# A change to a kernel

A Trainium2 kernel in Tile for eight cores. Each change is traced through the code before it is run; then its result is given, and at the end why.

## The inputs

From the reference program:

~~~python
kernel_name = 'mk_conv_seq_d2_conv_nchw512_r4_034d18'
~~~

The reference program's inputs, by name, type and shape, before any split over the cores:

~~~text
x: bfloat16 [32, 128, 32, 32]
L0_conv_W_theta: bfloat16 [64, 128]
L0_conv_b_theta: bfloat16 [64]
L0_conv_W_phi: bfloat16 [64, 128]
L0_conv_b_phi: bfloat16 [64]
L0_conv_W_fuse: bfloat16 [128, 128]
L0_conv_b_fuse: bfloat16 [128]
L1_conv_gn_w: bfloat16 [128]
L1_conv_gn_b: bfloat16 [128]
L1_conv_q_w: bfloat16 [128, 128]
L1_conv_q_b: bfloat16 [128]
L1_conv_k_w: bfloat16 [128, 128]
L1_conv_k_b: bfloat16 [128]
L1_conv_v_w: bfloat16 [128, 128]
L1_conv_v_b: bfloat16 [128]
L1_conv_p_w: bfloat16 [128, 128]
L1_conv_p_b: bfloat16 [128]
~~~

## The kernel

This version passes the check below.

~~~python
import numpy as np
import concourse.bass as bass
import concourse.tile as tile
from concourse import mybir
from concourse.libnrt import get_dma_mask_from_physical
from concourse.replica_groups import logical_to_physical_core_id
BF = mybir.dt.bfloat16
F32 = mybir.dt.float32
ALU = mybir.AluOpType
ACTF = mybir.ActivationFunctionType
ET = mybir.EngineType
N_CORES = 8
NIMG = 4
C = 128
HW = 1024
NK = HW // 128
EPS = 1e-5
GROUPS = [(0, 3), (3, 3), (6, 2)]
NHALF = 3
LAST_GROUPS = [(0, 2), (2, 2), (4, 1), (5, 1), (6, 1), (7, 1)]
CHUNKS = {3: 2, 2: 4, 1: 8}
def steps_of(groups):
    return [(g, k, CHUNKS[n]) for g, (_, n) in enumerate(groups) for k in range(0, NK, CHUNKS[n])]
SUM_LO, SUM_HI = 2.0 ** -80, 2.0 ** 80
def input_shard_spec():
    return {"x": (("core_a", "core_b", "hbm"), None, None, None)}
def kernel(tc: tile.TileContext, ins: dict, outs: list) -> None:
    nc = tc.nc
    x = ins["x"]
    out = outs[0]
    xv = x.rearrange("n c h w -> n c (h w)")
    ov = out.rearrange("n c h w -> c n (h w)")
    with (
        tc.tile_pool(name="const", bufs=1) as cp,
        tc.tile_pool(name="xp", bufs=1) as xp,
        tc.tile_pool(name="work", bufs=2) as wp,
        tc.tile_pool(name="pp", bufs=4) as pp,
        tc.tile_pool(name="small", bufs=4) as sp,
        tc.psum_pool(name="ps_s", bufs=2) as ps_s,
        tc.psum_pool(name="ps_o", bufs=2) as ps_o,
        tc.psum_pool(name="ps_m", bufs=2) as ps_m,
    ):
        xs = [xp.tile([C, HW], BF, name=f"x{i}") for i in range(NIMG)]
        def ld(eng, name, shape, src):
            t = cp.tile(shape, BF, name=name)
            eng.dma_start(out=t[:], in_=src)
            return t
        col = lambda ap: ap.rearrange("(p o) -> p o", o=1)
        w_th = ld(nc.sync, "w_th", [64, C], ins["L0_conv_W_theta"][:, :])
        w_ph = ld(nc.sync, "w_ph", [64, C], ins["L0_conv_W_phi"][:, :])
        nc.sync.dma_start(out=xs[0][:, 0:512], in_=xv[0][:, 0:512])
        w_fu = ld(nc.sync, "w_fu", [C, C], ins["L0_conv_W_fuse"][:, :])
        nc.sync.dma_start(out=xs[0][:, 512:HW], in_=xv[0][:, 512:HW])
        warm = cp.tile([C, 512], BF, name="warm")
        nc.vector.memset(warm[:], 0.0)
        ident = cp.tile([C, C], BF, name="ident")
        nc.vector.memset(ident[:], 1.0)
        nc.gpsimd.affine_select(out=ident[:], in_=ident[:], compare_op=ALU.is_equal, fill=0.0,
                                base=0, pattern=[[-1, C]], channel_multiplier=1)
        b_th = ld(nc.gpsimd, "b_th", [64, 1], col(ins["L0_conv_b_theta"]))
        b_fu = ld(nc.gpsimd, "b_fu", [C, 1], col(ins["L0_conv_b_fuse"]))
        nc.sync.dma_start(out=xs[1][:], in_=xv[1])
        w_q = ld(nc.sync, "w_q", [C, C], ins["L1_conv_q_w"][:, :])
        w_k = ld(nc.sync, "w_k", [C, C], ins["L1_conv_k_w"][:, :])
        w_v = ld(nc.sync, "w_v", [C, C], ins["L1_conv_v_w"][:, :])
        w_p = ld(nc.sync, "w_p", [C, C], ins["L1_conv_p_w"][:, :])
        gn_w = ld(nc.gpsimd, "gn_w", [C, 1], col(ins["L1_conv_gn_w"]))
        gn_b = ld(nc.gpsimd, "gn_b", [C, 1], col(ins["L1_conv_gn_b"]))
        q_b = ld(nc.gpsimd, "q_b", [C, 1], col(ins["L1_conv_q_b"]))
        v_b = ld(nc.gpsimd, "v_b", [C, 1], col(ins["L1_conv_v_b"]))
        p_b = ld(nc.gpsimd, "p_b", [C, 1], col(ins["L1_conv_p_b"]))
        for i in range(2, NIMG):
            nc.sync.dma_start(out=xs[i][:], in_=xv[i])
        gmat = cp.tile([C, C // 4, 4], F32, name="gmat")
        nc.vector.memset(gmat[:], 0.25)
        nc.gpsimd.affine_select(out=gmat[:], in_=gmat[:], compare_op=ALU.is_ge, fill=0.0,
                                base=0, pattern=[[-4, C // 4], [0, 4]], channel_multiplier=1)
        nc.gpsimd.affine_select(out=gmat[:], in_=gmat[:], compare_op=ALU.is_ge, fill=0.0,
                                base=3, pattern=[[4, C // 4], [0, 4]], channel_multiplier=-1)
        vts = []
        for i in range(3):
            vt = cp.tile([C, NK, C + 1], BF, name=f"vt{i}")
            nc.vector.memset(vt[:, :, C:C + 1], 1.0)
            vts.append(vt)
        ones = cp.tile([C, 1], BF, name="ones")
        nc.vector.memset(ones[:], 1.0)
        mhalf = cp.tile([C, 1], F32, name="mhalf")
        nc.vector.memset(mhalf[:], -0.5)
        gnw_f = cp.tile([C, 1], F32, name="gnw_f")
        gnb_f = cp.tile([C, 1], F32, name="gnb_f")
        bfu_f = cp.tile([C, 1], F32, name="bfu_f")
        def mm(o, l, r, start=True, stop=True, **k):
            return nc.tensor.matmul(o, l, r, start=start, stop=stop, **k)
        def misc(shape, dt=F32):
            return ps_m.tile(shape, dt, name="misc")
        wps = ps_o.tile([C, 512], F32, name="o")
        def busy(n):
            for _ in range(n):
                mm(wps[:, 0:256], warm[:, 0:C], warm[:, 0:256])
        def combined(wl, wr, nm):
            ps = misc([C, C])
            mm(ps[:], wl[:], wr[:])
            t = cp.tile([C, C], BF, name=nm)
            nc.vector.tensor_copy(out=t[:], in_=ps[:])
            return t
        def combined_bias(w, b, nm, add=None):
            ps = misc([C, 1])
            mm(ps[:], w[:], b[:])
            t = cp.tile([C, 1], F32, name=nm)
            if add is None:
                nc.vector.tensor_copy(out=t[:], in_=ps[:])
            else:
                nc.vector.tensor_tensor(out=t[:], in0=ps[:], in1=add[:], op=ALU.add)
            return t
        def transposed(w, nm):
            ps = misc([C, C], BF)
            nc.tensor.transpose(ps[:], w[:], ident[:])
            t = cp.tile([C, C], BF, name=nm)
            nc.vector.tensor_copy(out=t[:], in_=ps[:])
            return t
        L0 = {}
        L1 = {}
        def l1_weights():
            for d, b in ((bfu_f, b_fu), (gnw_f, gn_w), (gnb_f, gn_b)):
                nc.gpsimd.tensor_copy(out=d[:], in_=b[:])
            L1.update(at=combined(w_q, w_k, "at1"), scale=float(C) ** -0.5)
            yield
            L1.update(ab=combined_bias(w_k, q_b, "ab1"))
            wpT = transposed(w_p, "wpT")
            yield
            L1.update(wv=combined(w_v, wpT, "wv1"), bo=combined_bias(wpT, v_b, "bo1", add=p_b))
            yield
        vcnt = [0]
        recips = cp.tile([C, 2 * NIMG, NK], F32, name="recips")
        class Unit:
            def __init__(self, L, layer, i):
                self.L, self.layer, self.i = L, layer, i
                self.groups = LAST_GROUPS if layer == 1 and i == NIMG - 1 else GROUPS
                self.steps = steps_of(self.groups)
                self.vt = vts[vcnt[0] % 3]
                self.n = vcnt[0]
                vcnt[0] += 1
                self.S, self.P, self.O = {}, {}, {}
            def begin(self, src, resid, res):
                self.src, self.resid, self.res = src, resid, res
                self.y = wp.tile([C, HW], BF, name="y", bufs=2)
                self.on = wp.tile([C, NK, C], BF, name="on", bufs=2)
            def prep_y(self, g):
                q0, n = GROUPS[g]
                sl = slice(q0 * 128, (q0 + n) * 128)
                ps = misc([C, n * 128])
                mm(ps[:], self.L["at"][:], self.src[:, sl])
                nc.vector.tensor_scalar(out=self.y[:, sl], in0=ps[:],
                                        scalar1=self.L["ab"][:, 0:1], scalar2=None, op0=ALU.add)
            def prep_v(self, h):
                ps = misc([C, 4, C])
                for j in range(4):
                    k = 4 * h + j
                    mm(ps[:, j, :], self.src[:, k * 128:(k + 1) * 128], self.L["wv"][:])
                nc.vector.tensor_copy(out=self.vt[:, 4 * h:4 * h + 4, 0:C], in_=ps[:])
            def first_y(self):
                w, e = 256, GROUPS[0][1] * 128
                s0, s1 = (ps_s.tile([C, 2, 512], F32, name="s") for _ in range(2))
                mm(s0[:, 0, 0:w], self.L["at"][:], self.src[:, 0:w])
                mm(s1[:, 0, 0:e - w], self.L["at"][:], self.src[:, w:e])
                nc.scalar.activation(self.y[:, 0:w], s0[:, 0, 0:w], ACTF.Identity, bias=self.L["ab"][:, 0:1])
                nc.vector.tensor_scalar(out=self.y[:, w:e], in0=s1[:, 0, 0:e - w],
                                        scalar1=self.L["ab"][:, 0:1], scalar2=None, op0=ALU.add)
            def first_v(self, h):
                ps = misc([C, 2, C])
                for j in range(2):
                    k = 2 * h + j
                    mm(ps[:, j, :], self.src[:, k * 128:(k + 1) * 128], self.L["wv"][:])
                nc.vector.tensor_copy(out=self.vt[:, 2 * h:2 * h + 2, 0:C], in_=ps[:])
            def first_scores(self):
                w = GROUPS[0][1] * 128
                p = pp.tile([C, 2, w], BF, name="p")
                for k in range(2):
                    s = ps_s.tile([C, 2, 512], F32, name="s")[:, 0, 0:w] if k else ps_o.tile([C, w], F32, name="o")[:]
                    mm(s, self.src[:, k * 128:(k + 1) * 128], self.y[:, 0:w])
                    nc.scalar.activation(p[:, k], s, ACTF.Exp, scale=self.L["scale"])
                    self.first_v(k)
                self.P[0] = p
            def scores(self, st):
                g, k0, kn = self.steps[st]
                q0, n = self.groups[g]
                w = n * 128
                s = ps_s.tile([C, 2, 512], F32, name="s")
                for j in range(kn):
                    k = k0 + j
                    o = s[:, j // (kn // 2), (j % (kn // 2)) * w:(j % (kn // 2) + 1) * w]
                    mm(o, self.src[:, k * 128:(k + 1) * 128], self.y[:, q0 * 128:q0 * 128 + w])
                p = pp.tile([C, kn, w], BF, name="p")
                sv = s[:, :, 0:w] if kn == 2 else s[:].rearrange("p a (b w) -> p (a b) w", w=w)
                nc.scalar.activation(p[:], sv, ACTF.Exp, scale=self.L["scale"])
                self.P[st] = p
            def av(self, st, within=None):
                g, k0, kn = self.steps[st]
                q0, n = self.groups[g]
                if k0 == 0:
                    self.O[g] = ps_o.tile([C, n, C + 1], F32, name="o")
                p, o = self.P.pop(st), self.O[g]
                for j in range(kn):
                    k = k0 + j
                    for q in range(n):
                        mm(o[:, q, :], p[:, j, q * 128:(q + 1) * 128], self.vt[:, k, :],
                           start=(k == 0 and q == 0), stop=(k == NK - 1), skip_group_check=True)
                    if within and j == kn * 3 // 4 - 1:
                        within()
                if k0 + kn == NK:
                    self.norm(g)
            def last(self, st, late):
                g, k0, kn = self.steps[st]
                p = self.P.pop(st)
                s = ps_s.tile([C, 2, 512], F32, name="s")
                self.O[g] = o = s[:, 0:1, 0:C + 1]
                for k in range(kn):
                    mm(o[:, 0, :], p[:, k, :], self.vt[:, k, :], start=(k == 0), stop=(k == kn - 1))
                    if k == 1:
                        late()
                self.norm(g)
            def norm(self, g):
                q0, n = self.groups[g]
                o = self.O.pop(g)
                r = recips[:, self.n, q0:q0 + n]
                nc.vector.reciprocal(out=r, in_=o[:, :, C])
                if self.groups is LAST_GROUPS and g >= len(self.groups) - 2:
                    nc.scalar.activation(self.on[:, q0, :], o[:, 0, 0:C], ACTF.Identity, scale=r)
                    return
                nc.vector.tensor_tensor(
                    out=self.on[:, q0:q0 + n, :], in0=o[:, :, 0:C],
                    in1=r.unsqueeze(2).to_broadcast([C, n, C]), op=ALU.mult)
            def post(self, g):
                q0, n = self.groups[g]
                sl = slice(q0 * 128, (q0 + n) * 128)
                t = misc([C, n * 128], BF)
                for q in range(n):
                    nc.tensor.transpose(t[:, q * 128:(q + 1) * 128], self.on[:, q0 + q, :], ident[:])
                nc.vector.scalar_tensor_tensor(
                    out=self.res(g), in0=t[:], scalar=self.L["bo"][:, 0:1], in1=self.resid[:, sl],
                    op0=ALU.add, op1=ALU.add)
                if self.layer == 0:
                    if g == 0:
                        self.st = sp.tile([C, len(self.groups), 6], F32, name="st")
                    nc.vector.bn_stats(out=self.st[:, g, :], in_=self.res(g))
        def group_norm(x1, st):
            mv = sp.tile([C, 2], F32, name="mv")
            nc.vector.bn_aggr(out=mv[:], in_=st[:])
            nc.vector.scalar_tensor_tensor(out=mv[:, 1:2], in0=mv[:, 0:1], scalar=mv[:, 0:1],
                                           in1=mv[:, 1:2], op0=ALU.mult, op1=ALU.add)
            yield
            ps = misc([C, 2])
            mm(ps[:], gmat[:].rearrange("p a b -> p (a b)"), mv[:])
            yield
            g = sp.tile([C, 2], F32, name="g")
            nc.vector.tensor_copy(out=g[:], in_=ps[:])
            nv = sp.tile([C, 1], F32, name="nv")
            nc.vector.scalar_tensor_tensor(out=nv[:], in0=g[:, 0:1], scalar=g[:, 0:1],
                                           in1=g[:, 1:2], op0=ALU.mult, op1=ALU.subtract)
            rs = sp.tile([C, 1], F32, name="rs")
            nc.vector.tensor_scalar(out=nv[:], in0=nv[:], scalar1=0.0, scalar2=-1.0,
                                    op0=ALU.min, op1=ALU.mult)
            nc.vector.tensor_scalar(out=nv[:], in0=nv[:], scalar1=EPS, scalar2=None, op0=ALU.add)
            nc.gpsimd.tensor_tensor(out=rs[:], in0=nv[:], in1=mhalf[:], op=ALU.pow)
            yield
            a = sp.tile([C, 1], F32, name="a")
            nc.vector.tensor_tensor(out=a[:], in0=rs[:], in1=gnw_f[:], op=ALU.mult)
            nb = sp.tile([C, 1], F32, name="nb")
            nc.vector.scalar_tensor_tensor(out=nb[:], in0=g[:, 0:1], scalar=a[:, 0:1],
                                           in1=gnb_f[:], op0=ALU.mult, op1=ALU.subtract)
            h = wp.tile([C, HW], BF, name="h")
            nc.vector.tensor_scalar(out=h[:], in0=x1[:], scalar1=a[:, 0:1], scalar2=nb[:, 0:1],
                                    op0=ALU.mult, op1=ALU.subtract)
            yield h
        x1s = [xp.tile([C, HW], BF, name=f"x1_{i}") for i in range(NIMG)]
        WHOLE = NIMG - 2
        PIECES = [(i, 0, HW) for i in range(WHOLE)]
        PIECES += [(NIMG - 2, q0 * 128, n * 128) for q0, n in GROUPS]
        PIECES += [(NIMG - 1, q0 * 128, 256) for q0 in range(0, NK, 2)]
        HALVED = range(len(PIECES) - NHALF, len(PIECES))
        gather = [xp.tile([C, N_CORES, w], BF, name=f"ga{j}") for j, (_, _, w) in enumerate(PIECES)]
        flag = cp.tile([1, 1], F32, name="flag")
        flags = cp.tile([1, N_CORES, 1], F32, name="flags")
        def check_sums():
            f = sp.tile([C, 2 * NIMG * NK], F32, name="f")
            ok = sp.tile([C, 2 * NIMG * NK], BF, name="ok")
            rv = recips[:].rearrange("p u q -> p (u q)")
            nc.vector.tensor_scalar(out=f[:], in0=rv, scalar1=1.0 / SUM_HI, scalar2=None, op0=ALU.is_ge)
            nc.vector.scalar_tensor_tensor(out=ok[:], in0=rv, scalar=1.0 / SUM_LO, in1=f[:],
                                           op0=ALU.is_le, op1=ALU.mult)
            return ok
        def count(ok):
            ps = misc([1, 2 * NIMG * NK])
            mm(ps[:], ones[:], ok[:])
            nc.vector.tensor_reduce(out=flag[:], in_=ps[:], op=ALU.min, axis=mybir.AxisListType.X)
        with tc.manual_schedule(engines={ET.PE, ET.DVE, ET.Activation, ET.Pool}), \
             tc.collective(replica_groups=[list(range(N_CORES))],
                           shared_outs=[g[:] for g in gather] + [flags[:]], sems=len(PIECES) + NHALF + 2) as cc:
            FAR = {p: len(PIECES) + j for j, p in enumerate(HALVED)}
            LOCAL, FLAG = len(PIECES) + NHALF, len(PIECES) + NHALF + 1
            LATE = len(PIECES) - 2
            def part(t):
                return lambda g: t[:, GROUPS[g][0] * 128:(GROUPS[g][0] + GROUPS[g][1]) * 128]
            def own(u):
                def at(g):
                    q0, n = u.groups[g]
                    for piece, (pi, c0, w) in enumerate(PIECES):
                        if pi == u.i and c0 <= q0 * 128 < c0 + w:
                            return gather[piece][:, 0, q0 * 128 - c0:(q0 + n) * 128 - c0]
                return at
            def send(piece):
                now = piece < LATE
                for arm in tc.SwitchCoreId([ET.Pool, ET.SP] if now else [ET.Pool]):
                    rank, base, dst, masks = routes(arm)
                    if rank == 0:
                        cc.wait_entry_barrier(synchronizes=[gather[piece][:, 1:8, :]])
                        if now:
                            store(piece, masks)
                    else:
                        far = rank >= 4 and piece in FAR
                        cc.remote_dma(gather[piece][:, rank, :], gather[piece][:, 0, :],
                                      remote_sem=cc.sems[FAR[piece] if far else piece],
                                      pid=dst % 8, routing_id=arm.pa.rid,
                                      dma_engine_mask=masks[rank], local_sem=cc.sems[LOCAL])
            def routes(arm):
                rank = arm.logical % 8
                base = arm.logical - rank
                node = arm.pa.node_id
                dst = logical_to_physical_core_id(base, node)
                masks = {r: get_dma_mask_from_physical(logical_to_physical_core_id(base + r, node), dst)
                         for r in range(1, 8)}
                return rank, base, dst, masks
            def store(piece, masks):
                i, c0, w = PIECES[piece]
                halves = [(piece, 0, 4), (FAR[piece], 4, 8)] if piece in FAR else [(piece, 0, 8)]
                for sem, r0, r1 in halves:
                    first = max(r0, 1)
                    total = sum(masks[r].bit_count() for r in range(first, r1))
                    cc.wait_inc(cc.sems[sem], total, acquire=[gather[piece][:, first:r1, :]])
                    nc.sync.dma_start(out=ov.rearrange("c (r i) f -> c r i f", r=8)[:, r0:r1, i, c0:c0 + w],
                                      in_=gather[piece][:, r0:r1, :])
            def finish():
                for arm in tc.SwitchCoreId([ET.Pool, ET.SP]):
                    rank, base, dst, masks = routes(arm)
                    if rank == 0:
                        for piece in range(LATE, len(PIECES)):
                            store(piece, masks)
                    else:
                        cc.wait_inc(cc.sems[LOCAL], len(PIECES) * masks[rank].bit_count(),
                                    acquire_for_writing=[g[:, 0, :] for g in gather], block_collective=True)
            def deliver(u, g):
                q0, n = u.groups[g]
                for piece, (pi, c0, w) in enumerate(PIECES):
                    if pi == u.i and c0 <= q0 * 128 < c0 + w:
                        if (q0 + n) * 128 == c0 + w:
                            send(piece)
            order = [(0, 0), (0, 1), (1, 0), (0, 2), (1, 1), (0, 3), (1, 2), (1, 3)]
            l0 = {}
            def begin(u, h=None):
                if u.layer == 0:
                    u.begin(xs[u.i], xs[u.i], part(x1s[u.i]))
                    l0[u.i] = u
                else:
                    u.begin(h, x1s[u.i], own(u))
            gns = {}
            def norm(u, k):
                if k == 0:
                    gns[u.i] = group_norm(x1s[u.i], l0[u.i].st)
                h = next(gns[u.i])
                if k == 3:
                    begin(u, h)
            def plan(n):
                at, after = ({st: [] for st in range(len(units[n].steps))} for _ in range(2))
                u = units[n]
                if n == 0:
                    w = l1_weights()
                    for st in (2, 3, 4):
                        at[st].append(lambda: next(w))
                else:
                    at[0].append(lambda: u.prep_v(1))
                    at[2 if n in (1, 6, 7) else 3].append(lambda: u.prep_y(2))
                if n + 1 < len(units):
                    nx = units[n + 1]
                    if nx.layer == 0:
                        at[5].append(lambda: begin(nx))
                    elif nx.i in gns:
                        for st, k in ((0, 1), (1, 2), (2, 3)):
                            at[st].append(lambda k=k: norm(nx, k))
                    else:
                        after[1].append(lambda: norm(nx, 0))
                        for st, k in ((3, 1), (3, 2), (4, 3)):
                            at[st].append(lambda k=k: norm(nx, k))
                    at[6].append(lambda: nx.prep_y(0))
                    at[7].append(lambda: nx.prep_v(0))
                    at[8].append(lambda: nx.prep_y(1))
                if n + 2 < len(units) and units[n + 2].layer == 1 and units[n].i != units[n + 2].i:
                    at[9].append(lambda: norm(units[n + 2], 0))
                return at, after
            units = [Unit(L0 if layer == 0 else L1, layer, i) for layer, i in order]
            u0 = units[0]
            busy(11)
            wact = sp.tile([C, 1], F32, name="wact")
            nc.scalar.activation(wact[:], warm[:, 0:1], ACTF.Exp)
            L0.update(at=combined(w_th, w_ph, "at0"), bo=bfu_f, scale=0.125)
            busy(1)
            L0.update(ab=combined_bias(w_ph, b_th, "ab0"))
            u0.begin(xs[0], xs[0], part(x1s[0]))
            l0[0] = u0
            u0.first_y()
            L0["wv"] = transposed(w_fu, "wv0")
            busy(2)
            u0.first_scores()
            u0.scores(1)
            u0.prep_y(1)
            u0.av(0)
            u0.scores(2)
            u0.prep_v(1)
            u0.av(1)
            u0.scores(3)
            u0.prep_y(2)
            pend = []
            for n, u in enumerate(units):
                nxt = units[n + 1] if n + 1 < len(units) else None
                at, after = plan(n)
                NS = len(u.steps)
                for st in range(2 if n == 0 else 0, NS):
                    if st + 2 < NS:
                        u.scores(st + 2)
                    elif nxt is not None:
                        nxt.scores(st + 2 - NS)
                    for f in at[st]:
                        f()
                    def post():
                        if pend and pend[0][2] <= (n, st):
                            pu, pg, _ = pend.pop(0)
                            pu.post(pg)
                            if pu.layer == 1:
                                deliver(pu, pg)
                    if nxt is None and st == NS - 1:
                        u.last(st, post)
                        for g in (len(u.groups) - 2, len(u.groups) - 1):
                            u.post(g)
                        deliver(u, g)
                        break
                    if nxt is not None or st < 2:
                        post()
                    for f in after[st]:
                        f()
                    g, k0, kn = u.steps[st]
                    ending = nxt is None and st >= 2 and pend
                    block = ending and u.groups[pend[0][1]][1] == 1
                    u.av(st, within=post if ending and not block else None)
                    if block and st + 3 <= NS:
                        post()
                    if k0 + kn == NK:
                        lag = 1 if nxt is None and st + 3 < NS else 2
                        pend.append((u, g, (n, st + lag) if st + lag < NS else (n + 1, st + lag - NS)))
            count(check_sums())
            inc = cc.remote_dma_broadcast_einops(flags[:], flag[:], remote_sem=cc.sems[FLAG],
                                                 repeat="R p c -> S p R c")
            finish()
            cc.wait_inc(cc.sems[FLAG], inc, acquire=[flags[:]])
        low = sp.tile([1, 1], F32, name="low")
        bad = sp.tile([1, 1], mybir.dt.int32, name="bad")
        nc.vector.tensor_reduce(out=low[:], in_=flags[:].rearrange("p r c -> p (r c)"), op=ALU.min,
                                axis=mybir.AxisListType.X)
        nc.vector.tensor_scalar(out=bad[:], in0=low[:], scalar1=float(C) - 0.5, scalar2=None, op0=ALU.is_lt)
        cond = nc.values_load(bad[:], min_val=0, max_val=1)
        def safe_layer(L, src, resid, dst):
            y = wp.tile([C, HW], BF, name="y", bufs=2)
            vt = vts[0]
            for h in range(2):
                sl = slice(h * 512, (h + 1) * 512)
                ps = misc([C, 512])
                mm(ps[:], L["at"][:], src[:, sl])
                nc.vector.tensor_scalar(out=y[:, sl], in0=ps[:], scalar1=L["ab"][:, 0:1], scalar2=None,
                                        op0=ALU.add)
                ps = misc([C, 4, C])
                for j in range(4):
                    k = 4 * h + j
                    mm(ps[:, j, :], src[:, k * 128:(k + 1) * 128], L["wv"][:])
                nc.vector.tensor_copy(out=vt[:, 4 * h:4 * h + 4, 0:C], in_=ps[:])
            with tc.For_i(0, HW, 128) as q:
                sl = bass.ds(q, 128)
                yq = sp.tile([C, C], BF, name="yq")
                nc.vector.tensor_copy(out=yq[:], in_=y[:, sl])
                s = ps_s.tile([C, 2, 512], F32, name="s")
                for h in range(2):
                    mm(s[:, h, :], yq[:], src[:, h * 512:(h + 1) * 512])
                m = sp.tile([C, 1], F32, name="m")
                nc.vector.tensor_reduce(out=m[:], in_=s[:], op=ALU.max, axis=mybir.AxisListType.XY)
                nc.vector.tensor_scalar(out=m[:], in0=m[:], scalar1=-L["scale"], scalar2=None, op0=ALU.mult)
                p = pp.tile([C, HW], BF, name="p")
                nc.scalar.activation(p[:], s[:].rearrange("p a b -> p (a b)"), ACTF.Exp,
                                     bias=m[:, 0:1], scale=L["scale"])
                t = misc([C, HW], BF)
                for k in range(NK):
                    nc.tensor.transpose(t[:, k * 128:(k + 1) * 128], p[:, k * 128:(k + 1) * 128], ident[:])
                pt = pp.tile([C, HW], BF, name="p")
                nc.vector.tensor_copy(out=pt[:], in_=t[:])
                o = ps_o.tile([C, C + 1], F32, name="o")
                for k in range(NK):
                    mm(o[:], pt[:, k * 128:(k + 1) * 128], vt[:, k, :], start=(k == 0), stop=(k == NK - 1))
                r = sp.tile([C, 1], F32, name="r")
                nc.vector.reciprocal(out=r[:], in_=o[:, C:C + 1])
                on = sp.tile([C, C], BF, name="on1")
                nc.vector.tensor_scalar(out=on[:], in0=o[:, 0:C], scalar1=r[:, 0:1], scalar2=None, op0=ALU.mult)
                t = misc([C, C], BF)
                nc.tensor.transpose(t[:], on[:], ident[:])
                nc.vector.scalar_tensor_tensor(out=dst[:, sl], in0=t[:], scalar=L["bo"][:, 0:1],
                                               in1=resid[:, sl], op0=ALU.add, op1=ALU.add)
        with tc.If(cond != 0, preferred_fallthrough_block=False):
            res = pp.tile([C, NIMG, HW], BF, name="sres", bufs=1)
            xt = pp.tile([C, HW], BF, name="sx", bufs=1)
            x1t = pp.tile([C, HW], BF, name="sx1", bufs=1)
            x2t = pp.tile([C, HW], BF, name="sx2", bufs=1)
            with tc.For_i(0, NIMG, 1) as i:
                nc.sync.dma_start(out=xt[:], in_=x[bass.ds(i, 1)].rearrange("n c h w -> (n c) (h w)"))
                safe_layer(L0, xt, xt, x1t)
                st = sp.tile([C, 2, 6], F32, name="st2")
                for h in range(2):
                    nc.vector.bn_stats(out=st[:, h, :], in_=x1t[:, h * 512:(h + 1) * 512])
                safe_layer(L1, list(group_norm(x1t, st))[-1], x1t, x2t)
                nc.vector.tensor_copy(out=res[:, bass.ds(i, 1), :], in_=x2t[:].unsqueeze(1))
            ga = wp.tile([C, N_CORES, NIMG * HW], BF, name="safe", bufs=1)
            with tc.collective(replica_groups=[list(range(N_CORES))], shared_outs=[ga[:]], sems=1) as cc:
                inc = cc.remote_dma_broadcast_einops(ga[:], res[:].rearrange("p i f -> p (i f)"),
                                                     remote_sem=cc.sems[0], repeat="R p f -> S p R f")
                cc.wait_inc(cc.sems[0], inc, acquire=[ga[:]])
                nc.sync.dma_start(out=ov, in_=ga[:].rearrange("p r (i f) -> p (r i) f", i=NIMG))
~~~

## The check

Each version is built for the chip and then run in the instruction-level simulator with its race detector on. The run must end, and the outputs must be finite and agree with the reference within bounds. A version can fail by a data race, a semaphore race, a deadlock, NaN or inf, wrong values, a read of memory that it has not written, or a refusal by the build. The simulator fills memory that was never written with NaN and refuses most reads of bytes that still belong to an earlier tile. Tile gives a tile its slot at its first write; tiles of one tag take their slots in the order in which the code first writes them, while other ready work may be reordered; a deadlock over slots is found when the kernel is built. The race detector takes semaphore waits and drains, with what follows from them, as order. Queue order serves between TensorE's matmuls and transposes, except in the row-tile case below; on another engine it does not order a compute instruction's write after an earlier compute instruction's read, whatever the distance. It also counts as data races, when nothing orders them, two engines on one PSUM bank and 32-partition quadrant, reads included; two matmuls from different row tiles of one tiling mode into one bank and quadrant; and two Pool instructions in which different Q7 cores both read or both write the same 16 partitions, the cores being counted from each operand's start partition. A wait on an engine's compute instruction covers its earlier compute instructions. Most reads of SBUF or PSUM bytes last written under another tensor's name are refused, padding included.

## Change 1, to the kernel above

~~~diff
--- before.py
+++ after.py
@@ -18,6 +18,7 @@
 GROUPS = [(0, 3), (3, 3), (6, 2)]
 NHALF = 3
 LAST_GROUPS = [(0, 2), (2, 2), (4, 1), (5, 1), (6, 1), (7, 1)]
+ASIDE = [(0,), (0, 1, 2), (0, 1, 2), (0, 1, 2), (0, 1, 2), (0,), (0, 1), ()]
 CHUNKS = {3: 2, 2: 4, 1: 8}
 def steps_of(groups):
     return [(g, k, CHUNKS[n]) for g, (_, n) in enumerate(groups) for k in range(0, NK, CHUNKS[n])]
@@ -36,6 +37,7 @@
         tc.tile_pool(name="work", bufs=2) as wp,
         tc.tile_pool(name="pp", bufs=4) as pp,
         tc.tile_pool(name="small", bufs=4) as sp,
+        tc.tile_pool(name="turn", bufs=4) as tp,
         tc.psum_pool(name="ps_s", bufs=2) as ps_s,
         tc.psum_pool(name="ps_o", bufs=2) as ps_o,
         tc.psum_pool(name="ps_m", bufs=2) as ps_m,
@@ -139,17 +141,26 @@
                 self.steps = steps_of(self.groups)
                 self.vt = vts[vcnt[0] % 3]
                 self.n = vcnt[0]
+                self.aside = ASIDE[self.n]
                 vcnt[0] += 1
-                self.S, self.P, self.O = {}, {}, {}
+                self.P, self.O, self.T = {}, {}, {}
             def begin(self, src, resid, res):
                 self.src, self.resid, self.res = src, resid, res
+                if self.layer == 0:
+                    self.st = sp.tile([C, len(self.groups), 6], F32, name="st")
                 self.y = wp.tile([C, HW], BF, name="y", bufs=2)
                 self.on = wp.tile([C, NK, C], BF, name="on", bufs=2)
+            def queries(self, g):
+                q0, n = GROUPS[g]
+                v = self.src[:, q0 * 128:(q0 + n) * 128]
+                if g in self.aside:
+                    return v.rearrange("p (a q i) -> p q a i", a=4, q=n)
+                return v.rearrange("p (q a i) -> p q a i", a=4, q=n)
             def prep_y(self, g):
                 q0, n = GROUPS[g]
                 sl = slice(q0 * 128, (q0 + n) * 128)
                 ps = misc([C, n * 128])
-                mm(ps[:], self.L["at"][:], self.src[:, sl])
+                mm(ps[:], self.L["at"][:], self.queries(g))
                 nc.vector.tensor_scalar(out=self.y[:, sl], in0=ps[:],
                                         scalar1=self.L["ab"][:, 0:1], scalar2=None, op0=ALU.add)
             def prep_v(self, h):
@@ -161,8 +172,9 @@
             def first_y(self):
                 w, e = 256, GROUPS[0][1] * 128
                 s0, s1 = (ps_s.tile([C, 2, 512], F32, name="s") for _ in range(2))
-                mm(s0[:, 0, 0:w], self.L["at"][:], self.src[:, 0:w])
-                mm(s1[:, 0, 0:e - w], self.L["at"][:], self.src[:, w:e])
+                v = self.queries(0)
+                mm(s0[:, 0, 0:w], self.L["at"][:], v[:, 0:2])
+                mm(s1[:, 0, 0:e - w], self.L["at"][:], v[:, 2:3])
                 nc.scalar.activation(self.y[:, 0:w], s0[:, 0, 0:w], ACTF.Identity, bias=self.L["ab"][:, 0:1])
                 nc.vector.tensor_scalar(out=self.y[:, w:e], in0=s1[:, 0, 0:e - w],
                                         scalar1=self.L["ab"][:, 0:1], scalar2=None, op0=ALU.add)
@@ -230,6 +242,29 @@
                 nc.vector.tensor_tensor(
                     out=self.on[:, q0:q0 + n, :], in0=o[:, :, 0:C],
                     in1=r.unsqueeze(2).to_broadcast([C, n, C]), op=ALU.mult)
+                if g in self.aside:
+                    self.turn(g)
+            def turn(self, g):
+                q0, n = self.groups[g]
+                w = 32 * n
+                t = tp.tile([C, 4, w], BF, name="t")
+                nc.vector.transpose(t[:].rearrange("p b (q i) -> p q b i", q=n),
+                                    self.on[:, q0:q0 + n, :].rearrange("p q (b j) -> p q b j", b=4))
+                scr = nc.dram_tensor(f"turn{self.n}_{g}", [C, 4, w], BF, kind="Internal")
+                nc.sync.dma_start(out=scr[:, :, :], in_=t[:])
+                d = tp.tile([C, 4, w], BF, name="d")
+                for b in range(4):
+                    nc.sync.dma_start(out=d[32 * b:32 * b + 32], in_=scr[:, b, :].rearrange("(a j) r -> j a r", a=4))
+                rb = tp.tile([C, 4 * w], F32, name="rb")
+                nc.gpsimd.tensor_tensor(out=rb[:], in0=self.resid[:, q0 * 128:(q0 + n) * 128],
+                                        in1=self.L["bo"][:, 0:1].to_broadcast([C, 4 * w]), op=ALU.add)
+                self.T[g] = d, rb
+            def add(self, g):
+                d, rb = self.T.pop(g)
+                nc.gpsimd.tensor_tensor(out=self.res(g), in0=d[:].rearrange("p a r -> p (a r)"), in1=rb[:],
+                                        op=ALU.add)
+            def stats(self, g):
+                nc.vector.bn_stats(out=self.st[:, g, :], in_=self.res(g))
             def post(self, g):
                 q0, n = self.groups[g]
                 sl = slice(q0 * 128, (q0 + n) * 128)
@@ -240,9 +275,7 @@
                     out=self.res(g), in0=t[:], scalar=self.L["bo"][:, 0:1], in1=self.resid[:, sl],
                     op0=ALU.add, op1=ALU.add)
                 if self.layer == 0:
-                    if g == 0:
-                        self.st = sp.tile([C, len(self.groups), 6], F32, name="st")
-                    nc.vector.bn_stats(out=self.st[:, g, :], in_=self.res(g))
+                    self.stats(g)
         def group_norm(x1, st):
             mv = sp.tile([C, 2], F32, name="mv")
             nc.vector.bn_aggr(out=mv[:], in_=st[:])
@@ -419,6 +452,13 @@
             u0.scores(3)
             u0.prep_y(2)
             pend = []
+            turned = []
+            LAG = 7
+            def due(n, st):
+                while n + 1 < len(units) and st >= len(units[n].steps):
+                    st -= len(units[n].steps)
+                    n += 1
+                return n * 16 + st
             for n, u in enumerate(units):
                 nxt = units[n + 1] if n + 1 < len(units) else None
                 at, after = plan(n)
@@ -436,6 +476,9 @@
                             pu.post(pg)
                             if pu.layer == 1:
                                 deliver(pu, pg)
+                    while turned and turned[0][0] <= n * 16 + st:
+                        _, f = turned.pop(0)
+                        f()
                     if nxt is None and st == NS - 1:
                         u.last(st, post)
                         for g in (len(u.groups) - 2, len(u.groups) - 1):
@@ -452,7 +495,16 @@
                     u.av(st, within=post if ending and not block else None)
                     if block and st + 3 <= NS:
                         post()
-                    if k0 + kn == NK:
+                    if k0 + kn == NK and g in u.aside:
+                        def added(u=u, g=g):
+                            u.add(g)
+                            if u.layer == 1:
+                                deliver(u, g)
+                        turned.append((due(n, st + LAG), added))
+                        if u.layer == 0:
+                            turned.append((due(n, st + LAG + 1), lambda u=u, g=g: u.stats(g)))
+                        turned.sort(key=lambda e: e[0])
+                    elif k0 + kn == NK:
                         lag = 1 if nxt is None and st + 3 < NS else 2
                         pend.append((u, g, (n, st + lag) if st + lag < NS else (n + 1, st + lag - NS)))
             count(check_sums())
~~~

### Trace

1. The diff, hunk by hunk.
 - `ASIDE` lists, per unit number, the groups that leave the TensorE transpose path.
 - A pool `turn` with four slots per tag (`t`, `d`, `rb`) is added.
 - `begin` now makes `st`; `queries` permutes the moving operand of `prep_y` and `first_y`.
 - `norm` calls `turn`: DVE transpose, store to a DRAM scratch, four loads, and a Pool sum `rb`. `add` and `stats` finish the group.
 - `post` uses `stats`. The main loop gets `turned`, `LAG = 7`, `due`, and a branch that sends aside groups there instead of to `pend`.

2. Space, in bytes per partition, with small tiles padded to 32.
 - const: seven weights 1792, warm 1024, ident 256, seven bf16 columns 224, gmat 512, three `vt` 6240, five small columns 160, recips 256, derived weights and biases 1376, flags 64; 11904 in all.
 - xp: 8192 + 8192 + 65536 = 81920.
 - work: 12288 + 65536 = 77824.
 - pp: 8192 + 8192 + 6144 = 22528.
 - small: 1408 × 4 = 5632.
 - turn: `t` 4·96·2 = 768, `d` 768, `rb` 384·4 = 1536; 3072 × 4 = 12288.
 - The total is 212096. The Trainium skill's SBUF page gives about 208 KiB usable, which is 212992. That leaves less than 900 bytes: tight, but it fits on these figures.

3. Does the permutation come back out? For n = 3, `y` column (q, a, i) takes source column a·96 + q·32 + i. Softmax is per query, so row p = 32a + i of `on[:, q]` belongs to that position. The Trainium skill's Vector page says the DVE transposes independent 32×32 blocks: `t[32a+j, b, 32q+i] = on[32a+i, q, 32b+j]`. The load `scr[:, b, :].rearrange("(a j) r -> j a r", a=4)` gives `d[32b+j, a, 32q+i]`. Flattened as (a r), the column is 96a + 32q + i, the original position. For n = 2, a steps by 64 on both sides. Keys and values read `src` unpermuted. The values agree.

4. `first_y`: `v[:, 0:2]` has 2·4·32 = 256 columns, as `s0[:, 0, 0:w]` has; `v[:, 2:3]` has 128, as `s1` has. The operand has three free dims, which the four-dim operand encoding holds. Unit 7 has `()`, so its queries keep their order and `LAST_GROUPS` is unaffected.

5. Operands of the new instructions. The transpose is bf16 SBUF to SBUF on 128 partitions. Pool reads `resid`, `bo`, `d` and `rb`, all SBUF; no PSUM operand reaches it. All its operands start at partition 0, so each Q7 core keeps its own partitions. The DMAs have equal dtypes, and partitions are walked in dim 0 on the SBUF side: `d[32b:32b+32]` is [32, 4, w]. The (a j) regrouping is on the DRAM side, where it is legal.

6. Is `bo` written before the first `rb`? Unit 0's group 0 ends at step 3. `bfu_f` is copied on Pool by the first `next(w)`, run at step 2. `bo1` comes with the third, at step 4, long before unit 2. Closed.

7. Do the statistics arrive before `group_norm`? Ten-step units end groups at 3, 7 and 9.
 - Unit 0, aside (0,): add at 1.0, stats due(0, 11) = 17, i.e. 1.1. `norm(units[2], 0)` sits in `after[1]` of unit 1, behind both `post()` and the `turned` loop. Group 2's `post` is also due at (1, 1), before `after`.
 - Unit 1, all aside: adds at 2.0, 2.4 and 2.6, last stats at 2.7; unit 4's norm is `at[9]` of unit 2.
 - Unit 3: last stats at 4.7; unit 6's norm at 4.9.
 - Unit 5, aside (0,): stats at 6.1; unit 7's norm in `after[1]` of unit 6.
 Every row of `st` is written first. `st` has four slots and four layer-0 users, so moving its creation forces no reuse there.

8. Can the four slots jam? At the end of step 9 the groups ended at 3, 7 and 9 are outstanding; at 10 the first is added. At 13, those from 7, 9 and 13 are live; the one from 7 goes at 14. Three is the peak. Each slot's earlier `add` precedes the next writer in the manual Pool order, and no DVE or Pool instruction waits on something later in code.

9. SP carries these DMAs as well as rank 0's `store` waits. Could a wait there hold a load that its own wait needs? Rank 0 waits for pieces from ranks 1 to 7. Those ranks have no such store wait on SP. A store's slot 0 data depends on earlier `d` loads, so it cannot legally be scheduled ahead of them. The queue may be late, but no cycle forms.

10. Delivery order. Unit 6: group 0 at 7.0, group 2 through `pend` at 7.1, group 1 at 7.4. Pieces therefore leave as 2, 4, 3, among those of unit 7. Each piece has its own semaphore; `LOCAL` is waited only for the whole total in `finish`. All turned entries fall before the `break` at 7.7, and the whole pieces 0 and 1 go out only at their last group's add, 3.6 and 5.6.

11. The scratch is written by one SP DMA and read by four. The Trainium skill's DMA page says two DMAs on one queue are not ordered; only a completion wait orders them. No explicit wait is printed. Does dependency tracking cover it? `scr` names the same DRAM tensor in `out=scr[:, :, :]` and `in_=scr[:, b, :]`, both traced in the tile context, whose per-access RAW tracking emits semaphores. Each unit and group has its own name, so no reuse hazard arises. The printed lines show nothing that leaves it out, though it is not a pool tile.

12. WAR and RAW on `on`, `t`, `d`, `rb`, `x1s` and gather slot 0 all go through tiles. The Pool `add` before a remote DMA is one such tracked producer.

13. Nothing certain breaks. The riskiest access is the read of `scr` behind its store, closed by the shared name in `scr = nc.dram_tensor(...)` under tracked accesses; next is the space, with less than 900 bytes left. The forecast is a pass, with a data race as the main alternative.

Verdict before the run: it passes the check (chance of passing: 69 in 100).

### Result

The version passed the check.

## Why change 1 passed

A near version read memory that it had not written, or went out of bounds:

~~~text
concourse.bass_interp.WorkerFailure: Worker process crashed during simulation: 1 (exit code 1), 2 (exit code 1), 3 (exit code 1), 4 (exit code 1), 5 (exit code 1), 6 (exit code 1), 7 (exit code 1), 8 (exit code 1)
Worker 1 raised RuntimeError: Attempt to read data for sbuf tensor st_224 (id: 54) accessed memory that's partially uninitialized
(The other workers' errors are in this exception's `raised`, and on stderr.)
~~~

From that version to this one:

~~~diff
--- before.py
+++ after.py
@@ -19,5 +19,5 @@
 NHALF = 3
 LAST_GROUPS = [(0, 2), (2, 2), (4, 1), (5, 1), (6, 1), (7, 1)]
-ASIDE = [(0, 1), (0, 1, 2), (0, 1, 2), (0, 1, 2), (0, 1, 2), (0, 1), (0, 1), ()]
+ASIDE = [(0,), (0, 1, 2), (0, 1, 2), (0, 1, 2), (0, 1, 2), (0,), (0, 1), ()]
 CHUNKS = {3: 2, 2: 4, 1: 8}
 def steps_of(groups):
@@ -503,5 +503,5 @@
                         turned.append((due(n, st + LAG), added))
                         if u.layer == 0:
-                            turned.append((due(n, st + LAG + 2), lambda u=u, g=g: u.stats(g)))
+                            turned.append((due(n, st + LAG + 1), lambda u=u, g=g: u.stats(g)))
                         turned.sort(key=lambda e: e[0])
                     elif k0 + kn == NK:
~~~

The tightest place is the statistics of unit 0, which unit 2's `group_norm` reads through `bn_aggr(out=mv[:], in_=st[:])`. Unit 2's first norm is placed by `after[1].append(lambda: norm(nx, 0))`, so it is issued at unit 1, step 1. Every group's `bn_stats` must be issued before that.

Groups end at steps 3, 7 and 9. In this version only group 0 of unit 0 is aside. Its add is due at 3 + 7 = 10, which is unit 1 step 0, and its stats at 3 + 8 = 11, which is unit 1 step 1. The `while turned` loop stands ahead of `for f in after[st]`, so the row is written first. Groups 1 and 2 go through `post` at unit 0 step 9 and unit 1 step 1, the latter again ahead of `after`. Unit 5 with unit 7 has the same timing one step from late.

The near version used `LAG + 2` and `(0, 1)`. Group 0's stats then fell at unit 1 step 2 and group 1's at step 6, both after the read. Only group 2's row was written, which fits "partially uninitialized" on `st_224`. The message does not name the unit, but `manual_schedule` keeps the Vector engine in code order, and unit 0's `bn_aggr` is the first read there to meet unwritten rows. The deciding rule, from the check and the message, is that a Vector read of unwritten SBUF bytes is refused. Code order decides here because tracking cannot wait for a writer issued later.

The trace in hindsight. The forecast was right. Step 7 decided it: it placed each stats call against its norm, including unit 0 at 1.1 and unit 5 at 6.1, the two places where the near version was late. No step's conclusion is false, but one clause of step 8 is too wide: the "manual Pool order" covers only `rb`, since `d` is written by SP DMAs, which `manual_schedule` does not list, and `t` is written by the Vector engine and read by the store, not by `add`. Step 13 ranks the `scr` read as riskiest, while the near run broke at `st`. Step 11 rested on a guess, that accesses to a tensor made by `nc.dram_tensor` are tracked; the pass shows that no race was reported there and that the values agreed. Step 2's 212096 bytes fit, as the build accepted. Step 9's doubt about SP queueing is settled for the simulator. A chip run was not run.

To carry over. When a producer is deferred by a step lag in a static schedule, compute the step of each deferred write and of its first reader, and at an equal step check which loop in the body runs first.
